# Multi-scale linear-attention block with layer norms and routed expert feed-forward

A Trainium2 kernel in raw Bass, and a series of changes to it. Each change is traced through the code, then its result is given.

The kernel processes eight samples of 256 channels on a 32 by 32 grid: a query/key/value projection, depthwise taps with a grouped product, linear attention, two norms and a routed feed-forward. `schedule()` builds one list, `ORDER`, which the tensor, scalar, GpSimd and sync engines walk in turn, while VectorE walks its own list of depthwise taps with small tasks at fixed positions. Most products go through two PSUM banks `wbk`, paired by `bank_filled` and `bank_drained`. A feed-forward tile goes from a bank through Gelu into one of four `hb` slots, is scaled and split into `gh` and `gl` by `gsplit`, and is accumulated into `acc` by `second`. Each step of `fill` can emit one `ffn`, the `gsplit` items that are ready, the `second` of the tile `LAG` places back, and one waiting `base` item.

## The inputs

The reference program's inputs, by name, type and shape:

~~~text
x: float32 [8, 256, 32, 32]
L0_conv_qkv_w: float32 [768, 256, 1, 1]
L0_conv_agg_dw_w: float32 [768, 1, 5, 5]
L0_conv_agg_pw_w: float32 [768, 8, 1, 1]
L0_conv_proj_w: float32 [256, 512, 1, 1]
L0_conv_bn_gamma: float32 [256]
L0_conv_bn_beta: float32 [256]
L0_conv_bn_mean: float32 [256]
L0_conv_bn_var: float32 [256]
L0_ffn_router_w: float32 [11, 256]
L0_ffn_W1: float32 [6, 256, 341]
L0_ffn_b1: float32 [6, 341]
L0_ffn_W2: float32 [6, 341, 256]
L0_ffn_b2: float32 [6, 256]
~~~

## The kernel

This version passes the check below. Parts that the changes do not touch are left out, as marked.

~~~python
import numpy as np
from contextlib import ExitStack
import concourse.bass as bass
from concourse import mybir
F32 = mybir.dt.float32
F16 = mybir.dt.float16
U32 = mybir.dt.uint32
ALU = mybir.AluOpType
ACT = mybir.ActivationFunctionType
AX_X = mybir.AxisListType.X
P = 128
B, C, HH, WW = 8, 256, 32, 32
T = HH * WW
CT = C // P
QKV = 3 * C
QT = QKV // P
DIM = 8
TAPS = 5
E, F = 6, 341
FT = (E * F + P - 1) // P
NP_ = 11
CH = 512
NCH = T // CH
TT = T // P
HG = P // DIM
RD = P + HG
WB = 2
GB = 4
LAG = 3
STEP = CH // 2
X_SCALE, W_SCALE, G_SCALE = 256.0, 64.0, 16.0
LN_C_EPS, LN_T_EPS, ATT_EPS, BN_EPS = 1e-6, 1e-5, 1e-15, 1e-5
CENTER = (TAPS // 2) * TAPS + TAPS // 2
LAST_TAP = CENTER + 1
BASE_TAPS = [CENTER + TAPS, CENTER - TAPS, CENTER - 1, CENTER + 2 * TAPS, CENTER - 2 * TAPS, CENTER - 2]
PAIRS = (1, 2, 0)
def base_taps(s, m):
    return (0 if m in (2, 3) else len(BASE_TAPS)) if s == 0 else 3
def tap_order(s, pair):
    skip = BASE_TAPS[:base_taps(s, 2 * pair)] + [CENTER, LAST_TAP]
    return [CENTER] + [t for t in range(TAPS * TAPS) if t not in skip] + [LAST_TAP, None]
def tap_ops(s):
    return [(pair, tap, m) for pair in PAIRS for tap in tap_order(s, pair) for m in (2 * pair, 2 * pair + 1)]
def schedule():
    o = []
    given = set()
    waiting = []
    stream = [(s, f) for s in range(B) for f in range(NCH * FT)]
    todo = list(stream)
    unsplit = []
    def give(*items, n=1):
        for it in items:
            o.append(it)
            given.add(it)
            if it[0] in BANKED and n > 1:
                base(n)
    def base(n):
        o.extend(waiting[:n])
        del waiting[:n]
    def rest():
        base(len(waiting))
    def add_base(s, a):
        waiting.extend(("base", s, m, i) for m in (a, a + 1) for i in range(base_taps(s, m)))
    def second(k):
        s, n = stream[k]
        give(("second", s, n))
        if n % FT == FT - 1:
            give(("final", s, n // FT))
    def fill(k):
        for _ in range(k):
            if todo and ("low", todo[0][0], 1, CT - 1) in given and (("exp", todo[0][0]) in given or todo[0][1] < 2):
                i = len(stream) - len(todo)
                give(("ffn",) + todo.pop(0))
                while unsplit and ("exp", unsplit[0][0]) in given:
                    give(("gsplit",) + unsplit.pop(0))
                unsplit.append(stream[i])
                if i >= LAG:
                    second(i - LAG)
            base(1)
    def left(s):
        return sum(it[0] == s for it in todo)
    def qkv(s, m):
        return [("qkv", s, m, ch) for ch in range(NCH)]
    def agg(s, m):
        return [("agg", s, m, ch) for ch in range(NCH)]
    def norm_in(s):
        return [[("squares", s, 0, 0)], [("squares", s, 0, 1), ("sums", s, 0)],
                [], [("stats", s, 0), ("rnorm", s, 0)], [],
                [("rbc", s, 0, 0), ("rbc", s, 0, 1)], [("apply", s, 0, 0)], [("apply", s, 0, 1)]]
    def norm_out(s):
        return [[("high", s, 0, 0)], [("low", s, 0, 0), ("high", s, 0, 1)], [("low", s, 0, 1)]]
    give(("squares", 0, 0, 0), ("squares", 0, 0, 1), ("sums", 0, 0), ("weights", 0), ("stats", 0, 0), ("rnorm", 0, 0), ("rbc", 0, 0, 0), ("rbc", 0, 0, 1), ("apply", 0, 0, 0),
         ("apply", 0, 0, 1), ("weights", 1), ("high", 0, 0, 0), ("low", 0, 0, 0), ("high", 0, 0, 1), ("low", 0, 0, 1))
    give(*[it for m in range(2, QT) for it in qkv(0, m)])
    add_base(0, 2)
    add_base(0, 4)
    for j in range(B + 1):
        d, c, a, f = j < B, j >= 1, j + 1 < B, j + 2 < B
        new, nxt = j - 1, j + 1
        n = 3 if j == 0 else 1
        if c:
            give(*agg(new, 0), *agg(new, 1))
            fill(1)
            for t in range(TT):
                give(("att", new, 1, t))
                if t == 3:
                    fill(1)
                    give(("scale", new, 1, 0))
            give(("scale", new, 1, 1))
        if j == 0:
            for group in norm_in(1)[:2]:
                give(*group)
        if d:
            give(*qkv(j, 0), *qkv(j, 1), n=n)
            add_base(j, 0)
            if j == 0:
                for group in norm_in(1)[2:]:
                    give(*group, n=n)
        out = norm_out(nxt) if a else [[], [], []]
        toks = [("tok", j, t) for t in range(TT)] if d else []
        if c:
            fill(2)
            give(*[("back", new, 1, ch, g) for ch in range(NCH) for g in range(2)])
            fill(1)
            give(("proj", new, 0, 0), *out[0], *toks[:2])
            give(("proj", new, 0, 1), *toks[2:4])
            give(("proj", new, 1, 0), *out[1], *toks[4:6])
            give(("proj", new, 1, 1), *toks[6:])
        else:
            give(*out[0], *out[1])
        if c:
            give(*out[2])
            fill(1 if d else 2)
            give(("squares", new, 1, 0), ("squares", new, 1, 1), ("sums", new, 1))
        else:
            give(*out[2], *toks, n=n)
        if d:
            give(("relu_q", j, 0))
            give(("kv", j, 0, 0), ("kv", j, 0, 1), n=n)
            give(("mask", j, 0), ("relu_q", j, 1))
        if c:
            fill(1)
            give(("stats", new, 1), ("rnorm", new, 1))
            fill(1)
        if d:
            give(*[("att", j, 0, t) for t in range(4)], n=n)
        if c:
            fill(1 if d else 2)
            give(("rbc", new, 1, 0), ("rbc", new, 1, 1), ("apply", new, 1, 0), ("apply", new, 1, 1))
        if d:
            give(("scale", j, 0, 0))
            give(*[("att", j, 0, t) for t in range(4, TT)], n=n)
        if c:
            give(("high", new, 1, 0))
            fill(1 if d else 2)
            give(("high", new, 1, 1))
        if d:
            give(("scale", j, 0, 1))
        if c:
            give(("low", new, 1, 0), ("low", new, 1, 1))
            if a:
                give(*qkv(nxt, 2))
            give(("logits", new))
        if d:
            give(*[("back", j, 0, ch, g) for ch in range(NCH) for g in range(2)], n=n)
        if c:
            if a:
                give(*qkv(nxt, 3))
            else:
                fill(1)
            fill(left(new - 1) + 2)
            give(("exp", new))
        rest() if j == 0 else None
        if d:
            give(*agg(j, 2), *agg(j, 3))
            if a and c:
                add_base(nxt, 2)
        if j == 0:
            give(*qkv(1, 2), *qkv(1, 3))
            add_base(1, 2)
        if d:
            for group in norm_in(j + 2) if f else [[]] * 4:
                give(*group)
                fill(1)
            fill(1)
            give(*agg(j, 4))
            fill(1)
            give(*agg(j, 5))
            fill(1)
            if a:
                for m in (4, 5):
                    for it in qkv(nxt, m):
                        give(it)
                        fill(1)
                add_base(nxt, 4)
            else:
                fill(4)
            give(("kv", j, 1, 0))
            fill(2)
            give(("kv", j, 1, 1))
            fill(1)
            give(("mask", j, 1))
            while left(new) > KEEP and new >= 0:
                fill(1)
            if j == 0:
                rest()
    k = len(stream)
    fill(k)
    rest()
    give(("gsplit",) + stream[-1])
    for i in range(k - LAG, k):
        second(i)
    return o
KEEP = 9
BANKED = ("qkv", "agg", "kv", "stats", "rbc", "att", "back", "proj", "tok", "logits", "ffn")
ORDER = schedule()
FILL = {it: n for n, it in enumerate([it for it in ORDER if it[0] in BANKED])}
BASE_NO = {it[1:]: n + 1 for n, it in enumerate([it for it in ORDER if it[0] == "base"])}
def taps_before(s, pair):
    done = sum(len(tap_ops(i)) for i in range(s))
    return done + sum(2 * len(tap_order(s, p)) for p in PAIRS[:PAIRS.index(pair)])
def taps_done(s, pair):
    return taps_before(s, pair) + 2 * len(tap_order(s, pair))
def norm_before():
    runs = [(it[1], it[2]) for it in ORDER if it[0] == "squares" and it[3] == 0]
    return dict(zip(runs[1:], runs))
def sum_b_before():
    users, prev, table = {}, {}, {}
    for it in ORDER:
        if it[0] == "proj":
            prev, slots = dict(users), [it[3]]
        elif it[0] == "final":
            prev, slots = dict(users), range(CT)
        else:
            continue
        for m in slots:
# ... lines 237 to 239 left out
NORM_BEFORE = norm_before()
SUM_B_BEFORE = sum_b_before()
def build(nc, x, w_qkv, w_dw, w_pw, w_proj, bn, bn_rows, w_router, w1, b1, w2, b2, parts, out):
    with ExitStack() as ctx:
        def sb(name, shape, dt=F32):
            return ctx.enter_context(nc.sbuf_tensor(name, shape, dt))
        def sem(name):
            return ctx.enter_context(nc.semaphore(name))
# ... lines 248 to 281 left out
        sum_b = sb("sum_b", [P, 2, CH])
        hb = sb("hb", [P, GB, CH])
        gh, gl = (sb(n, [P, GB, CH], F16) for n in ("gh", "gl"))
        st = [sb(f"st{i}", [P, 2, TT]) for i in range(2)]
        sv = [sb(f"sv{i}", [P, 4, TT]) for i in range(2)]
# ... lines 287 to 304 left out
        dacc = ctx.enter_context(nc.psum_tensor("dacc", [P, 2, T], F32))
        acc = ctx.enter_context(nc.psum_tensor("acc", [P, CT, CH], F32))
        wbk = [ctx.enter_context(nc.psum_tensor(f"wbk{i}", [P, CH], F32)) for i in range(WB)]
# ... lines 308 to 348 left out
        g_scaled = sem("g_scaled")
        g_low = sem("g_low")
        summed_up = sem("summed_up")
        acc_drained = sem("acc_drained")
        out_made = sem("out_made")
# ... lines 354 to 356 left out
        NB = CT * NCH
        ROUTE = 13
        block = ctx.enter_context(nc.Block())
        def drained(it):
            return FILL[it] + 1
        def clip(tap):
            dy, dx = tap // TAPS - TAPS // 2, tap % TAPS - TAPS // 2
            oy, iy, ny = max(0, -dy), max(0, dy), HH - abs(dy)
            ox, ix, nx = max(0, -dx), max(0, dx), WW - abs(dx)
            return (slice(oy, oy + ny), slice(ox, ox + nx)), (slice(iy, iy + ny), slice(ix, ix + nx))
        @block.sync
        def _(sp):
# ... lines 369 to 388 left out
            for it in ORDER:
# ... lines 390 to 393 left out
                elif it[0] == "final":
# ... lines 395 to 397 left out
                    sp.dma_start(out[s, :, c * CH:(c + 1) * CH].rearrange("(k p) n -> p k n", p=P),
                                 yr[:, :, c * CH:(c + 1) * CH]).then_inc(out_stored, 16)
                    if c == NCH - 1 and s + 2 < B:
                        sp.wait_ge(out_stored, (s + 1) * (16 * NCH))
                        sp.dma_start(yr[:], x[s + 2].rearrange("(k p) n -> p k n", p=P)).then_inc(yr_loaded, 16)
            sp.wait_ge(out_stored, B * NCH * 16)
        @block.tensor
        def _(pe):
# ... lines 406 to 420 left out
            pe.wait_ge(q_centred, 4)
            pe.wait_ge(consts_made, 1)
            def split_product(dst, wh, wl, dh, dl, m, c):
                parts = [(w, d, k) for w, d in ((wh, dh), (wh, dl), (wl, dh)) for k in range(CT)]
                for i, (w, d, k) in enumerate(parts):
                    last = nc.tensor.matmul(dst, w[:, k, m * P:(m + 1) * P], d[:, k, c * CH:(c + 1) * CH],
                                            start=(i == 0), stop=(i == len(parts) - 1))
                return last
            def second(s, f):
                c, t = f // FT, f % FT
                pe.wait_ge(g_low, s * (NCH * FT) + (f + 1))
                for m in range(CT):
                    if t == 0 and s + c > 0:
                        pe.wait_ge(acc_drained, (s * NCH + c - 1) * CT + (m + 1))
                    for i, (w, d) in enumerate(((w2h, gh), (w2h, gl), (w2l, gh))):
                        last = nc.tensor.matmul(acc[:, m, :], w[:, t, m * P:(m + 1) * P], d[:, f % GB, :],
                                                start=(t == 0 and i == 0), stop=(t == FT - 1 and i == 2),
                                                skip_group_check=True)
                if t == FT - 1:
                    last.then_inc(summed_up, 1)
            for it in ORDER:
                what, s = it[:2]
                if what == "second":
                    second(s, it[2])
                    continue
                if what not in BANKED:
                    continue
                n = FILL[it]
                if n >= WB:
                    pe.wait_ge(bank_drained, n - WB + 1)
                b = wbk[n % WB]
                if what == "qkv":
                    m, c = it[2:]
                    if m == 2 and c == 0:
                        pe.wait_ge(low_made[0], s * 2 + 2)
                        if s == 0:
                            pe.wait_ge(q_split, 1)
                    last = split_product(b[:], wqh, wql, xh, xl, m, c)
                elif what == "agg":
# ... lines 460 to 464 left out
                    if m < 2:
                        last = nc.tensor.matmul(b[:], pw[:, m, :], dwo[:, m, c * CH:(c + 1) * CH],
                                                start=True, stop=True)
                    else:
                        for i in range(CH // P):
                            o = c * CH + i * P
                            last = nc.tensor.matmul(b[:, i * P:(i + 1) * P], dwo[:, m, o:o + P], pw[:, m, :],
                                                    start=True, stop=True)
                elif what == "tok":
                    t = it[2]
                    if t == 0:
                        pe.wait_ge(bank_drained, drained(("qkv", s, 5, NCH - 1)))
                    for i in range(4):
                        last = nc.tensor.transpose(b[:, i * P:(i + 1) * P], qkvs[:, 2 + i, t * P:(t + 1) * P], ident[:])
                elif what == "kv":
                    h, g = it[2:]
                    if g == 0:
                        pe.wait_ge(bank_drained, drained(("agg", s, 5, NCH - 1) if h else ("tok", s, TT - 1)))
                    for t in range(TT):
                        last = nc.tensor.matmul(b[:, 0:P + 1], kt[:, t, g, :], vt[:, t, g, 0:P + 1],
                                                start=(t == 0), stop=(t == TT - 1))
                elif what == "att":
                    h, t = it[2:]
                    if t == 0:
                        pe.wait_ge(kvm_made[h], s * 4 + 4)
                        if h == 0:
                            pe.wait_ge(q_relued, s * 2 + 2)
                        else:
                            pe.wait_ge(bank_drained, drained(("agg", s, 1, NCH - 1)))
                    for g in range(2):
                        last = nc.tensor.matmul(b[:, g * RD:(g + 1) * RD], qr[:, g, t * P:(t + 1) * P],
                                                kvm[:, g, :], start=True, stop=True)
                elif what == "back":
                    h, c, g = it[2:]
                    if g == 0:
# ... lines 500 to 502 left out
                elif what == "proj":
                    c, m = it[2:]
                    if m == 0:
                        pe.wait_ge(bank_drained, drained(("back", s, 1, c, 1)))
                    for k in range(2 * CT):
                        last = nc.tensor.matmul(b[:], wp[:, k, m * P:(m + 1) * P],
                                                (ac, qr)[k // CT][:, k % CT, c * CH:(c + 1) * CH],
                                                start=(k == 0), stop=(k == 2 * CT - 1))
                elif what == "stats":
                    L = it[2]
                    for q in range(2):
                        pe.wait_ge(summed[L], s * 2 + (q + 1))
                        data = rb[:, :] if q == 0 else nrm[:, 0, :]
                        for t in range(TT):
                            last = nc.tensor.matmul(b[:, q * STEP + t:q * STEP + t + P], data[:, t * P:(t + 1) * P],
                                                    mean_w[:], start=True, stop=True)
                elif what == "rbc":
# ... lines 520 to 522 left out
                    for t in range(c * (CH // P), (c + 1) * (CH // P)):
                        o = (t - c * (CH // P)) * P
                        last = nc.tensor.matmul(b[:, o:o + P], sv[L][:, 3, t:t + 1].to_broadcast([P, P]), spread[:],
                                                start=True, stop=True)
                elif what == "logits":
                    pe.wait_ge(high_made[1], s * 2 + 2)
                    for k in range(CT):
# ... lines 530 to 538 left out
        def _(act):
            act.wait_ge(consts_made, 1)
            def sum_b_free(it, m):
                prev = SUM_B_BEFORE[it[:2] + (it[2], m, it[0])]
                if prev:
                    act.wait_ge(y_made if prev[0] == "proj" else out_made, prev[1] * NB + prev[2] * CT + m + 1)
            for it in ORDER:
                what, s = it[:2]
                if what == "weights":
                    if s == 0:
                        act.wait_ge(q_centred, 4)
                        nc.scalar.activation(wqh[:], wqr, ACT.Copy, scale=W_SCALE).then_inc(q_high, 1)
                        act.wait_ge(setup_dve, 2)
                        nc.scalar.activation(bnr[:, 1, :], bnr[:, 1, :], ACT.Sqrt).then_inc(bn_root, 1)
                        nc.scalar.activation(bnc[:, 3, :], bnc[:, 3, :], ACT.Sqrt).then_inc(bn_root, 1)
                    else:
                        act.wait_ge(w1_centred, 4)
                        nc.scalar.activation(w1h[:], w1r, ACT.Copy, scale=W_SCALE).then_inc(w_high, 1)
                        act.wait_ge(w2_loaded, 32)
                        for i in range(2):
                            nc.scalar.activation(w2h[:, i * (FT // 2):(i + 1) * (FT // 2)], w2r[i], ACT.Copy,
                                                 scale=W_SCALE).then_inc(w_high, 1)
                    continue
                if what == "base":
# ... lines 563 to 565 left out
                    if i == 0:
                        if s == 0:
                            act.wait_ge(weights_ready, 1)
                        act.wait_ge(bank_drained, drained(("qkv", s, m, NCH - 1)))
                        (oy, ox), (iy, ix) = clip(BASE_TAPS[0])
                        d3 = dwo[:, m, :].rearrange("p (y x) -> p y x", x=WW)
                        ins = nc.scalar.activation(d3[:, oy, :], x3[:, iy, :], ACT.Copy, scale=w)
                    else:
                        if BASE_NO[s, m, i] > 2:
                            act.wait_ge(tap_added, BASE_NO[s, m, i] - 2)
                        ins = nc.scalar.activation(tapb[:, i % 2, :], qkvs[:, m, :], ACT.Copy, scale=w)
                    ins.then_inc(tap_scaled, 1)
                    continue
                if what == "high":
                    L, m = it[2:]
                    act.wait_ge(normed[L], s * 2 + (m + 1))
                    if L == 0:
                        nc.scalar.activation(xh[:, m, :], nrm[:, m, :], ACT.Copy).then_inc(high_made[0], 1)
                    else:
                        nc.scalar.activation(ths[s % 2][:, m, :], nrm[:, m, :], ACT.Copy,
                                             accum_out=us[:, m:m + 1]).then_inc(high_made[1], 1)
                    continue
                if what == "gsplit":
                    f = it[2]
                    if f == 0:
                        act.wait_ge(route, s * ROUTE + ROUTE)
                    act.wait_ge(bank_drained, drained(("ffn", s, f)))
                    w = ewg[s % 2][:, f % FT:f % FT + 1]
                    nc.scalar.activation(gh[:, f % GB, :], hb[:, f % GB, :], ACT.Copy, scale=w).then_inc(g_high, 1)
                    nc.scalar.activation(hb[:, f % GB, :], hb[:, f % GB, :], ACT.Copy, scale=w).then_inc(g_scaled, 1)
                    continue
                if what == "squares":
                    L, m = it[2:]
                    if m == 0:
                        if L == 0:
                            act.wait_ge(x_loaded, s * 16 + 16)
                        else:
                            act.wait_ge(y_made, s * NB + NB)
                        if (s, L) in NORM_BEFORE:
                            ps, pL = NORM_BEFORE[s, L]
                            act.wait_ge(low_made[pL], ps * 2 + 2)
                    nc.scalar.activation(nrm[:, m, :], (xa, yrs[s % 2])[L][:, m, :], ACT.Square
                                         ).then_inc(squared[L], 1)
                    continue
                if what == "relu_q":
                    g = it[2]
                    act.wait_ge(bank_drained, drained(("qkv", s, g, NCH - 1)))
                    nc.scalar.activation(qr[:, g, :], qkvs[:, g, :], ACT.Relu).then_inc(q_relued, 1)
                    continue
                if what == "exp":
                    act.wait_ge(max_made, s + 1)
                    nc.scalar.activation(ex[:, 0:NP_], lg[:, 0:NP_], ACT.Exp, bias=rt[:, 0:1],
                                         accum_out=rt[:, 1:2]).then_inc(exp_made, 1)
                    nc.scalar.activation(rt[:, 2:4], mx[:, 0:2], ACT.Exp, bias=rt[:, 0:1]).then_inc(exp_made, 1)
                    continue
                if what == "final":
                    c = it[2]
                    act.wait_ge(summed_up, s * NCH + (c + 1))
                    for m in range(CT):
                        sum_b_free(it, m)
                        nc.scalar.activation(sum_b[:, m, :], acc[:, m, :], ACT.Identity,
                                             scale=1.0 / (W_SCALE * G_SCALE),
                                             bias=obs[s % 2][:, m:m + 1]).then_inc(acc_drained, 1)
                    continue
                if what not in BANKED:
                    continue
                n = FILL[it]
                act.wait_ge(bank_filled, n + 1)
                b = wbk[n % WB]
                if what == "qkv":
                    m, c = it[2:]
                    if c == 0 and m % 2 == 0 and s > 0:
                        act.wait_ge(taps, taps_done(s - 1, m // 2))
                        if m == 0:
                            act.wait_ge(q_relued, s * 2)
                    last = nc.scalar.activation(qkvs[:, m, c * CH:(c + 1) * CH], b[:], ACT.Copy,
                                                scale=1.0 / (X_SCALE * W_SCALE))
                elif what == "agg":
# ... lines 644 to 648 left out
                    elif m < 4:
                        last = nc.scalar.activation(kt[:, tl, m - 2, :], bt, ACT.Relu)
                    else:
                        last = nc.scalar.activation(vt[:, tl, m - 4, 0:P], bt, ACT.Copy)
                elif what == "tok":
# ... lines 654 to 659 left out
                elif what == "att":
                    t = it[3]
                    bt = b[:, 0:2 * RD].rearrange("p (g n) -> p g n", g=2)
                    nc.scalar.activation(kt[:, t, :, :], bt[:, :, 0:P], ACT.Copy)
                    last = nc.scalar.activation(den[:, t, :, :], bt[:, :, P:RD], ACT.Copy, bias=ATT_EPS)
                elif what == "back":
                    h, c, g = it[2:]
                    last = nc.scalar.activation((ac, qr)[h][:, g, c * CH:(c + 1) * CH], b[:], ACT.Copy)
                elif what == "proj":
                    sum_b_free(it, it[3])
                    last = nc.scalar.activation(sum_b[:, it[3], :], b[:], ACT.Identity, bias=pbias[:, it[3]:it[3] + 1])
                elif what == "stats":
                    bt = b[:].rearrange("p (q n) -> p q n", n=STEP)
                    last = nc.scalar.activation(st[it[2]][:], bt[:, :, 0:TT], ACT.Copy)
                elif what == "rbc":
                    L, c = it[2:]
                    last = nc.scalar.activation(rb[:, c * CH:(c + 1) * CH], b[:], ACT.Copy)
                elif what == "logits":
                    last = nc.scalar.activation(lg[:, 0:NP_], b[:, 0:NP_], ACT.Copy, scale=1.0 / (T * X_SCALE))
                elif what == "ffn":
                    f = it[2]
                    last = nc.scalar.activation(hb[:, f % GB, :], b[:], ACT.Gelu, bias=b1s[:, f % FT:f % FT + 1],
                                                scale=1.0 / (X_SCALE * W_SCALE))
                last.then_inc(bank_drained, 1)
        @block.gpsimd
        def _(pool):
            chain = [0]
            def after(ins):
                chain[0] += 1
                ins.then_inc(setup_pool, 1)
                pool.wait_ge(setup_pool, chain[0])
            nc.gpsimd.memset(mean_w[:], 1.0 / C).then_inc(mean_made, 1)
            after(nc.gpsimd.memset(ident[:], 0.0))
            after(nc.gpsimd.affine_select(out=ident[:], in_=ident[:], compare_op=ALU.not_equal, fill=1.0, base=0,
                                          pattern=[[-1, P]], channel_multiplier=1))
            for tile, w in ((blk[:].rearrange("p (h i) -> p h i", i=DIM), DIM), (hm[:].unsqueeze(2), 1)):
                after(nc.gpsimd.memset(tile, 1.0))
                after(nc.gpsimd.affine_select(out=tile, in_=tile, compare_op=ALU.is_ge, fill=0.0, base=0,
                                              pattern=[[-DIM, HG], [0, w]], channel_multiplier=1))
                after(nc.gpsimd.affine_select(out=tile, in_=tile, compare_op=ALU.is_ge, fill=0.0, base=DIM - 1,
                                              pattern=[[DIM, HG], [0, w]], channel_multiplier=-1))
            after(nc.gpsimd.memset(spread[:], 0.0))
            after(nc.gpsimd.affine_select(out=spread[:], in_=spread[:], compare_op=ALU.not_equal, fill=X_SCALE, base=0,
                                          pattern=[[-1, P]], channel_multiplier=1))
            after(nc.gpsimd.memset(mhalf[:], -0.5))
# ... lines 705 to 709 left out
            def norm_sums(s, L):
                src = (xa, yrs[s % 2])[L]
                if L == 0:
                    pool.wait_ge(x_loaded, s * 16 + 16)
                else:
                    pool.wait_ge(y_made, s * NB + NB)
                nc.gpsimd.tensor_tensor(rb[:, :], src[:, 0, :], src[:, 1, :], ALU.add).then_inc(summed[L], 1)
                pool.wait_ge(squared[L], s * 2 + 2)
                nc.gpsimd.tensor_tensor(nrm[:, 0, :], nrm[:, 0, :], nrm[:, 1, :], ALU.add).then_inc(summed[L], 1)
            def norm_scale(s, L):
                pool.wait_ge(bank_drained, drained(("stats", s, L)))
                m, q = st[L][:, 0, :], st[L][:, 1, :]
                nc.gpsimd.tensor_tensor(sv[L][:, 0, :], m, m, ALU.mult).then_inc(ln_chain[L], 1)
                pool.wait_ge(ln_chain[L], s * 4 + 1)
                nc.gpsimd.tensor_tensor(sv[L][:, 1, :], q, sv[L][:, 0, :], ALU.subtract).then_inc(ln_chain[L], 1)
                pool.wait_ge(ln_chain[L], s * 4 + 2)
                pool.sem_inc(pool_gate, 1)
                nc.gpsimd.tensor_scalar(sv[L][:, 2, :], sv[L][:, 1, :], 1.0, (LN_C_EPS, LN_T_EPS)[L], ALU.mult, ALU.add
                                        ).then_inc(ln_chain[L], 1)
                pool.wait_ge(ln_chain[L], s * 4 + 3)
                nc.gpsimd.tensor_tensor(sv[L][:, 3, :], sv[L][:, 2, :], mhalf[:], ALU.pow).then_inc(ln_chain[L], 1)
            def norm_apply(s, L, m):
                src = (xa, yrs[s % 2])[L]
                pool.wait_ge(bank_drained, drained(("rbc", s, L, NCH - 1)))
                nc.gpsimd.tensor_tensor(nrm[:, m, :], src[:, m, :], rb[:, :], ALU.mult).then_inc(normed[L], 1)
            def lows(s, L, m):
                high, low = ((xh, xl), (ths[s % 2], tls[s % 2]))[L]
                pool.wait_ge(high_made[L], s * 2 + (m + 1))
                nc.gpsimd.tensor_tensor(low[:, m, :], nrm[:, m, :], high[:, m, :], ALU.subtract
                                        ).then_inc(low_made[L], 1)
            def mask_kv(s, h):
                pool.wait_ge(bank_drained, drained(("kv", s, h, 1)))
                pool.sem_inc(pool_gate, 1)
                for g in range(2):
                    nc.gpsimd.tensor_tensor(kvm[:, g, 0:P], kvr[:, g, 0:P], blk[:], ALU.mult).then_inc(kvm_made[h], 1)
                    nc.gpsimd.tensor_scalar(kvm[:, g, P:RD], hm[:], kvr[:, g, P:P + 1], 0.0, ALU.mult, ALU.add
                                            ).then_inc(kvm_made[h], 1)
            def scale_att(s, h, c):
                pool.wait_ge(rden_made[h], s * 2 + (c + 1))
                tl = slice(c * (CH // P), (c + 1) * (CH // P))
                v = kt[:, tl].rearrange("p t g (h i) -> p (t g h) i", i=DIM)
                r = den[:, tl].rearrange("p t g h -> p (t g h)").unsqueeze(2).to_broadcast([P, CH // P * 2 * HG, DIM])
                nc.gpsimd.tensor_tensor(v, v, r, ALU.mult).then_inc(att_scaled[h], 1)
            for it in ORDER:
# ... lines 754 to 756 left out
                elif what == "base":
                    m, i = it[2:]
                    no = BASE_NO[s, m, i]
                    pool.wait_ge(tap_scaled, no)
                    d3 = dwo[:, m, :].rearrange("p (y x) -> p y x", x=WW)
                    if i == 0:
                        pool.sem_inc(pool_gate, 1)
                        ins = nc.gpsimd.memset(d3[:, HH - 1:HH, :], 0.0)
                    else:
                        pool.wait_ge(tap_added, no - 1)
                        (oy, ox), (iy, ix) = clip(BASE_TAPS[i])
                        t3 = tapb[:, i % 2, :].rearrange("p (y x) -> p y x", x=WW)
                        ins = nc.gpsimd.tensor_tensor(d3[:, oy, ox], d3[:, oy, ox], t3[:, iy, ix], ALU.add)
                    ins.then_inc(tap_added, 1)
                elif what == "low":
                    lows(s, *it[2:])
                elif what == "rnorm":
                    norm_scale(s, it[2])
                elif what == "apply":
# ... lines 776 to 793 left out
                elif what == "gsplit":
                    f = it[2]
                    no = s * (NCH * FT) + (f + 1)
                    pool.wait_ge(g_scaled, no)
                    nc.gpsimd.tensor_tensor(gl[:, f % GB, :], hb[:, f % GB, :], gh[:, f % GB, :], ALU.subtract
                                            ).then_inc(g_low, 1)
        @block.vector
        def _(dve):
# ... lines 802 to 844 left out
            def rden_task(s, h, c):
                dve.wait_ge(bank_drained, drained(("att", s, h, (c + 1) * (CH // P) - 1)))
                tl = slice(c * (CH // P), (c + 1) * (CH // P))
                nc.vector.reciprocal(den[:, tl], den[:, tl]).then_inc(rden_made[h], 1)
            def max_task(s):
                dve.wait_ge(bank_drained, drained(("logits", s)))
                dve.sem_inc(dve_gate, 1)
                nc.vector.max(mx[:], lg[:]).then_inc(route, 1)
                dve.wait_ge(route, s * ROUTE + 1)
                dve.sem_inc(dve_gate, 1)
                nc.vector.max_index(ix[:], mx[:], lg[:]).then_inc(route, 1)
                nc.vector.tensor_scalar(rt[:, 0:1], mx[:, 0:1], -1.0, None, ALU.mult).then_inc(max_made, 1)
# ... lines 857 to 890 left out
            def small_task(what, s):
                if what[0] == "rden":
                    rden_task(s, what[1], what[2])
                elif what[0] == "max":
                    max_task(s)
                else:
                    route_task(s)
                    ew_task(s, s % 2)
            OF_LAST = {16: ("rden", 1, 0), 21: ("rden", 1, 1), 76: ("max",), 84: ("route",)}
            OF_THIS = {62: ("rden", 0, 0), 68: ("rden", 0, 1)}
            for s in range(B + 1):
# ... lines 902 to 905 left out
                for n, (pair, tap, m) in enumerate(tap_ops(s)):
                    if n in OF_LAST and s > 0:
                        small_task(OF_LAST[n], s - 1)
                    if n in OF_THIS:
                        small_task(OF_THIS[n], s)
                    no = taps_before(s, PAIRS[0]) + n
                    a3 = dacc[:, m % 2, :].rearrange("p (y x) -> p y x", x=WW)
                    o3 = dwo[:, m, :].rearrange("p (y x) -> p y x", x=WW)
                    i3 = qkvs[:, m, :].rearrange("p (y x) -> p y x", x=WW)
                    if no > 1:
                        dve.wait_ge(taps, no - 1)
                    if tap is None:
                        ins = nc.vector.tensor_copy(o3[:, :, WW - 1:WW], a3[:, :, WW - 1:WW])
                    elif tap == CENTER:
                        w = dww[:, m, tap:tap + 1]
                        if base_taps(s, m):
                            dve.wait_ge(tap_added, BASE_NO[s, m, base_taps(s, m) - 1])
                            ins = nc.vector.scalar_tensor_tensor(out=dacc[:, m % 2, :], in0=qkvs[:, m, :], scalar=w,
                                                                 in1=dwo[:, m, :], op0=ALU.mult, op1=ALU.add)
                        else:
                            dve.wait_ge(bank_drained, drained(("qkv", s, m, NCH - 1)))
                            ins = nc.vector.tensor_scalar(dacc[:, m % 2, :], qkvs[:, m, :], w, None, ALU.mult)
                    else:
                        (oy, ox), (jy, jx) = clip(tap)
                        dst = o3 if tap == LAST_TAP else a3
                        ins = nc.vector.scalar_tensor_tensor(
                            out=dst[:, oy, ox], in0=i3[:, jy, jx], scalar=dww[:, m, tap:tap + 1],
# ... lines 933 to 949 left out
def kernel(x, L0_conv_qkv_w, L0_conv_agg_dw_w, L0_conv_agg_pw_w, L0_conv_proj_w, L0_conv_bn_gamma, L0_conv_bn_beta,
# ... lines 951 to 953 left out
    def by_part(a):
        a = np.asarray(a)
        return a.reshape(C // DIM, 3, DIM, -1).transpose(1, 0, 2, 3).reshape(QKV, -1)
# ... lines 957 to 981 left out
    args = [nc.dram_tensor(n, a.shape, F32, kind="ExternalInput").ap() for n, a in arrays.items()]
    out = nc.dram_tensor("out", (B, C, T), F32, kind="ExternalOutput").ap()
# ... lines 984 to 987 left out
~~~

## The check

Each version is built for the chip and then run in the instruction-level simulator with its race detector on. The run must end, and the outputs must be finite and agree with the reference within bounds. A version can fail by a data race (a PSUM bank conflict among them), a semaphore race, a deadlock, NaN or inf, wrong values, a read of memory that it has not written, or a refusal by the build. The simulator fills memory that was never written with NaN and refuses most reads of bytes that still belong to an earlier tile.

## Change 1, to the kernel above

~~~diff
--- before.py
+++ after.py
@@ -678,6 +678,9 @@
                     last = nc.scalar.activation(lg[:, 0:NP_], b[:, 0:NP_], ACT.Copy, scale=1.0 / (T * X_SCALE))
                 elif what == "ffn":
                     f = it[2]
+                    no = s * (NCH * FT) + f
+                    if no >= GB:
+                        act.wait_ge(g_low, no - GB + 1)
                     last = nc.scalar.activation(hb[:, f % GB, :], b[:], ACT.Gelu, bias=b1s[:, f % FT:f % FT + 1],
                                                 scale=1.0 / (X_SCALE * W_SCALE))
                 last.then_inc(bank_drained, 1)
~~~

The change makes the scalar engine wait on `g_low`, from the fifth `ffn` tile onward, before Gelu writes `hb[:, f % GB, :]`. Two things are to be checked: whether the threshold `no - GB + 1` covers the GpSimd subtract that last read that `hb` slot, and whether the `gsplit` that raises `g_low` that far always precedes the waiting `ffn` in `ORDER`.

`NCH * FT` is 2 × 16, so `no` numbers the tiles 0 to 255 in stream order, and with `GB = 4` tile i shares its `hb` slot with tile i − 4. The last reader of that slot is the subtract in `gsplit`, which runs behind `pool.wait_ge(g_scaled, no)` and carries the `g_low` increment. One increment per tile puts `g_low` at i − 3 when subtract i − 4 is complete. `no - GB + 1` is i − 3, so Gelu starts only after that read.

`fill` emits `gsplit` i − 4 no later than the step of `ffn` i − 2: one step after its own `ffn`, or two where `f` is 0 and `exp` was missing. With `LAG = 3`, the step of `ffn` i − 1 ends with `second` i − 4, where PE waits for `g_low` to reach i − 3 before it fills the bank of `ffn` i. Gelu stands behind `act.wait_ge(bank_filled, n + 1)` for that bank. The new wait is already met when it is reached, so it cannot block.

Verdict: it passes the check.

Result: the version passed the check.

## Change 2, on top of change 1

~~~diff
--- before.py
+++ after.py
@@ -26,7 +26,7 @@
 RD = P + HG
 WB = 2
 GB = 4
-LAG = 3
+LAG = 4
 STEP = CH // 2
 X_SCALE, W_SCALE, G_SCALE = 256.0, 64.0, 16.0
 LN_C_EPS, LN_T_EPS, ATT_EPS, BN_EPS = 1e-6, 1e-5, 1e-15, 1e-5
@@ -85,7 +85,7 @@
         return [("agg", s, m, ch) for ch in range(NCH)]
     def norm_in(s):
         return [[("squares", s, 0, 0)], [("squares", s, 0, 1), ("sums", s, 0)],
-                [], [("stats", s, 0), ("rnorm", s, 0)], [],
+                [], [("stats", s, 0), ("rnorm", s, 0)], [], [],
                 [("rbc", s, 0, 0), ("rbc", s, 0, 1)], [("apply", s, 0, 0)], [("apply", s, 0, 1)]]
     def norm_out(s):
         return [[("high", s, 0, 0)], [("low", s, 0, 0), ("high", s, 0, 1)], [("low", s, 0, 1)]]
@@ -103,8 +103,9 @@
             fill(1)
             for t in range(TT):
                 give(("att", new, 1, t))
+                if t in (2, 5):
+                    fill(1)
                 if t == 3:
-                    fill(1)
                     give(("scale", new, 1, 0))
             give(("scale", new, 1, 1))
         if j == 0:
@@ -119,8 +120,10 @@
         out = norm_out(nxt) if a else [[], [], []]
         toks = [("tok", j, t) for t in range(TT)] if d else []
         if c:
-            fill(2)
-            give(*[("back", new, 1, ch, g) for ch in range(NCH) for g in range(2)])
+            fill(1)
+            give(("back", new, 1, 0, 0), ("back", new, 1, 0, 1))
+            fill(1)
+            give(("back", new, 1, 1, 0), ("back", new, 1, 1, 1))
             fill(1)
             give(("proj", new, 0, 0), *out[0], *toks[:2])
             give(("proj", new, 0, 1), *toks[2:4])
@@ -160,10 +163,10 @@
             give(("low", new, 1, 0), ("low", new, 1, 1))
             if a:
                 give(*qkv(nxt, 2))
-            give(("logits", new))
         if d:
             give(*[("back", j, 0, ch, g) for ch in range(NCH) for g in range(2)], n=n)
         if c:
+            give(("logits", new))
             if a:
                 give(*qkv(nxt, 3))
             else:
@@ -179,7 +182,7 @@
             give(*qkv(1, 2), *qkv(1, 3))
             add_base(1, 2)
         if d:
-            for group in norm_in(j + 2) if f else [[]] * 4:
+            for group in norm_in(j + 2) if f else [[]] * 5:
                 give(*group)
                 fill(1)
             fill(1)
~~~

The change raises `LAG` to 4, redistributes the `fill` calls, splits the second-half `back` items by chunk and moves `logits` after the first-half `back`. Two things are to be checked: whether every `gsplit`, the last included, is ordered after the `second` that read the `gh` slot it overwrites, and whether `logits` still precedes everything that waits on `max_made`.

`gsplit` k overwrites `gh` slot k % 4, last read by `second` k − 4. Its own wait ties it to PE through drains that stand behind `bank_filled`. Inside `fill`, the step of `ffn` k ends with `second` k − 4, and `gsplit` k follows `ffn` k + 1. Matmuls complete in program order (the Trainium skill, "PSUM — Partial Sum Buffer"), so the drain of `ffn` k + 1 covers that `second`.

Tile 255 has no next `ffn`; `give(("gsplit",) + stream[-1])` emits it after `rest()`. `second` 251 comes after `ffn` 255, so `act.wait_ge(bank_drained, drained(("ffn", s, f)))` proves PE only through `ffn` 255. Four of the six matmuls of `second` 251 read `gh` slot 251 % 4 = 3, and the Copy for tile 255 writes slot 3 unordered against them. `gl` slot 3 has the same gap, but its write waits for `g_scaled`, raised after the `gh` write.

`logits` still precedes `exp`, and on VectorE `max` at 76 follows `rden` at 62 and 68. The `gh` write is a data race.

Verdict: it fails with a data race.

Result: the version failed with a data race.

~~~text
RaceCondition: Single-core race (core 0)
WRITE(gh) without proper synchronization with prior op READ(gh) which is PE instruction #5478, but this WRITE is only synchronized with PE instructions through #5472.
Prior Instruction I-6934 :  PE Matmult out=[dt.float32@acc_set+512:[[1024, 128], [1, 512]]] in=[dt.float16@gh_set+1536:[[2048, 128], [1, 512]], dt.float16@w2l_set+2944:[[4096, 128], [1, 128]]] start_tensor_calc=False stop_tensor_calc=False tile_size=(128, 128) tile_position=(0, 0) 
Current Instruction I-10461 : ACT Activation wait:S[bank_drained]>=824 out=[dt.float16@gh_set+1536:[[2048, 128], [1, 512]]] in=[dt.float32@hb_set+1536:[[2048, 128], [1, 512]], 0, dt.float32@ewg1_set+15:[[22, 128], [1, 1]], 0] func=ActivationFunctionType.Copy  update:S[g_high]++1
~~~

## Change 3, on top of change 1

This one passes the check and is taken as given; some later changes start from it.

~~~diff
--- before.py
+++ after.py
@@ -26,7 +26,7 @@
 RD = P + HG
 WB = 2
 GB = 4
-LAG = 3
+LAG = 4
 STEP = CH // 2
 X_SCALE, W_SCALE, G_SCALE = 256.0, 64.0, 16.0
 LN_C_EPS, LN_T_EPS, ATT_EPS, BN_EPS = 1e-6, 1e-5, 1e-15, 1e-5
@@ -85,7 +85,7 @@
         return [("agg", s, m, ch) for ch in range(NCH)]
     def norm_in(s):
         return [[("squares", s, 0, 0)], [("squares", s, 0, 1), ("sums", s, 0)],
-                [], [("stats", s, 0), ("rnorm", s, 0)], [],
+                [], [("stats", s, 0), ("rnorm", s, 0)], [], [],
                 [("rbc", s, 0, 0), ("rbc", s, 0, 1)], [("apply", s, 0, 0)], [("apply", s, 0, 1)]]
     def norm_out(s):
         return [[("high", s, 0, 0)], [("low", s, 0, 0), ("high", s, 0, 1)], [("low", s, 0, 1)]]
@@ -103,8 +103,9 @@
             fill(1)
             for t in range(TT):
                 give(("att", new, 1, t))
+                if t in (2, 5):
+                    fill(1)
                 if t == 3:
-                    fill(1)
                     give(("scale", new, 1, 0))
             give(("scale", new, 1, 1))
         if j == 0:
@@ -160,10 +161,10 @@
             give(("low", new, 1, 0), ("low", new, 1, 1))
             if a:
                 give(*qkv(nxt, 2))
-            give(("logits", new))
         if d:
             give(*[("back", j, 0, ch, g) for ch in range(NCH) for g in range(2)], n=n)
         if c:
+            give(("logits", new))
             if a:
                 give(*qkv(nxt, 3))
             else:
@@ -179,7 +180,7 @@
             give(*qkv(1, 2), *qkv(1, 3))
             add_base(1, 2)
         if d:
-            for group in norm_in(j + 2) if f else [[]] * 4:
+            for group in norm_in(j + 2) if f else [[]] * 5:
                 give(*group)
                 fill(1)
             fill(1)
@@ -436,8 +437,7 @@
                         last = nc.tensor.matmul(acc[:, m, :], w[:, t, m * P:(m + 1) * P], d[:, f % GB, :],
                                                 start=(t == 0 and i == 0), stop=(t == FT - 1 and i == 2),
                                                 skip_group_check=True)
-                if t == FT - 1:
-                    last.then_inc(summed_up, 1)
+                last.then_inc(summed_up, 1)
             for it in ORDER:
                 what, s = it[:2]
                 if what == "second":
@@ -590,6 +590,9 @@
                     if f == 0:
                         act.wait_ge(route, s * ROUTE + ROUTE)
                     act.wait_ge(bank_drained, drained(("ffn", s, f)))
+                    no = s * (NCH * FT) + f
+                    if no >= GB:
+                        act.wait_ge(summed_up, no - GB + 1)
                     w = ewg[s % 2][:, f % FT:f % FT + 1]
                     nc.scalar.activation(gh[:, f % GB, :], hb[:, f % GB, :], ACT.Copy, scale=w).then_inc(g_high, 1)
                     nc.scalar.activation(hb[:, f % GB, :], hb[:, f % GB, :], ACT.Copy, scale=w).then_inc(g_scaled, 1)
@@ -620,7 +623,7 @@
                     continue
                 if what == "final":
                     c = it[2]
-                    act.wait_ge(summed_up, s * NCH + (c + 1))
+                    act.wait_ge(summed_up, (s * NCH + c + 1) * FT)
                     for m in range(CT):
                         sum_b_free(it, m)
                         nc.scalar.activation(sum_b[:, m, :], acc[:, m, :], ACT.Identity,
~~~

## Change 4, on top of change 1

~~~diff
--- before.py
+++ after.py
@@ -85,7 +85,7 @@
         return [("agg", s, m, ch) for ch in range(NCH)]
     def norm_in(s):
         return [[("squares", s, 0, 0)], [("squares", s, 0, 1), ("sums", s, 0)],
-                [], [("stats", s, 0), ("rnorm", s, 0)], [],
+                [], [("stats", s, 0), ("rnorm", s, 0)], [], [],
                 [("rbc", s, 0, 0), ("rbc", s, 0, 1)], [("apply", s, 0, 0)], [("apply", s, 0, 1)]]
     def norm_out(s):
         return [[("high", s, 0, 0)], [("low", s, 0, 0), ("high", s, 0, 1)], [("low", s, 0, 1)]]
@@ -103,8 +103,9 @@
             fill(1)
             for t in range(TT):
                 give(("att", new, 1, t))
+                if t in (2, 5):
+                    fill(1)
                 if t == 3:
-                    fill(1)
                     give(("scale", new, 1, 0))
             give(("scale", new, 1, 1))
         if j == 0:
@@ -160,10 +161,10 @@
             give(("low", new, 1, 0), ("low", new, 1, 1))
             if a:
                 give(*qkv(nxt, 2))
-            give(("logits", new))
         if d:
             give(*[("back", j, 0, ch, g) for ch in range(NCH) for g in range(2)], n=n)
         if c:
+            give(("logits", new))
             if a:
                 give(*qkv(nxt, 3))
             else:
@@ -179,7 +180,7 @@
             give(*qkv(1, 2), *qkv(1, 3))
             add_base(1, 2)
         if d:
-            for group in norm_in(j + 2) if f else [[]] * 4:
+            for group in norm_in(j + 2) if f else [[]] * 5:
                 give(*group)
                 fill(1)
             fill(1)
@@ -590,6 +591,9 @@
                     if f == 0:
                         act.wait_ge(route, s * ROUTE + ROUTE)
                     act.wait_ge(bank_drained, drained(("ffn", s, f)))
+                    no = s * (NCH * FT) + f
+                    if no >= GB:
+                        act.wait_ge(summed_up, no - GB + 1)
                     w = ewg[s % 2][:, f % FT:f % FT + 1]
                     nc.scalar.activation(gh[:, f % GB, :], hb[:, f % GB, :], ACT.Copy, scale=w).then_inc(g_high, 1)
                     nc.scalar.activation(hb[:, f % GB, :], hb[:, f % GB, :], ACT.Copy, scale=w).then_inc(g_scaled, 1)
@@ -678,9 +682,6 @@
                     last = nc.scalar.activation(lg[:, 0:NP_], b[:, 0:NP_], ACT.Copy, scale=1.0 / (T * X_SCALE))
                 elif what == "ffn":
                     f = it[2]
-                    no = s * (NCH * FT) + f
-                    if no >= GB:
-                        act.wait_ge(g_low, no - GB + 1)
                     last = nc.scalar.activation(hb[:, f % GB, :], b[:], ACT.Gelu, bias=b1s[:, f % FT:f % FT + 1],
                                                 scale=1.0 / (X_SCALE * W_SCALE))
                 last.then_inc(bank_drained, 1)
~~~

The change shifts `fill` and `logits` positions, removes the `g_low` wait before Gelu and adds a `summed_up` wait in `gsplit`. Two things are to be checked: whether `summed_up`, as `second` increments it, can reach `no - GB + 1` when `gsplit` waits for it, and whether the GpSimd read of an `hb` slot is still ordered before the Gelu that overwrites it.

`second` raises `summed_up` only under `if t == FT - 1:`, and `FT` is 16, so the first increment comes with tile 15. The first `gsplit` with `no >= GB` is tile 4, where `no - GB + 1` is 1. The scalar engine therefore stops ahead of the `gh` write of tile 4 until `second` 15 has run. That `second` waits for `g_low` to reach 16. `g_low` grows by one per GpSimd subtract, and the fifth subtract waits for `g_scaled` to reach 5. The fifth `g_scaled` increment belongs to the second activation of `gsplit` 4, behind the stopped wait. The scalar engine waits for PE, PE for GpSimd, and GpSimd for the scalar engine; `summed_up` stays at 0 and `g_low` at 4.

At the `hb` place, `LAG` is 3, so PE passes `second` i − 4, with `g_low` at i − 3, before it fills the bank of `ffn` i. Gelu waits for that fill through `bank_filled`, so the slot stays ordered. The circle at `summed_up` deadlocks the kernel.

Verdict: it deadlocks.

Result: the version deadlocked.

~~~text
DeadlockException: Deadlock detected!
simulate(): machine quiescent with 34 timeline(s) still parked — deadlock:
  core 0 I-10784: parked on SemWait { wait: SyncWait { sync_type: semaphore, id: 150, ant_name: Some("g_scaled"), wait_mode: sem_ge_imm, wait_value: Some(5), wait_reg: None }, receive_overhead_ns: 35 }
  core 0 I-10786: parked on DeviceAcquire { device: Engine { engine: Pool, component: WAIT_STAGE }, role: OTHER, parts: DeviceParts { mask: 65535, mode: 0 } }
  core 0 I-12736: parked on SemWait { wait: SyncWait { sync_type: semaphore, id: 137, ant_name: Some("tap_added"), wait_mode: sem_ge_imm, wait_value: Some(48), wait_reg: None }, receive_overhead_ns: 7 }
  core 0 I-12738: parked on DeviceAcquire { device: Engine { engine: DVE, component: WAIT_STAGE }, role: OTHER, parts: DeviceParts { mask: 65535, mode: 0 } }
[cut]
~~~

## Change 5, on top of change 3

~~~diff
--- before.py
+++ after.py
@@ -26,7 +26,7 @@
 RD = P + HG
 WB = 2
 GB = 4
-LAG = 4
+LAG = 3
 STEP = CH // 2
 X_SCALE, W_SCALE, G_SCALE = 256.0, 64.0, 16.0
 LN_C_EPS, LN_T_EPS, ATT_EPS, BN_EPS = 1e-6, 1e-5, 1e-15, 1e-5
@@ -120,8 +120,10 @@
         out = norm_out(nxt) if a else [[], [], []]
         toks = [("tok", j, t) for t in range(TT)] if d else []
         if c:
-            fill(2)
-            give(*[("back", new, 1, ch, g) for ch in range(NCH) for g in range(2)])
+            fill(1)
+            give(("back", new, 1, 0, 0), ("back", new, 1, 0, 1))
+            fill(1)
+            give(("back", new, 1, 1, 0), ("back", new, 1, 1, 1))
             fill(1)
             give(("proj", new, 0, 0), *out[0], *toks[:2])
             give(("proj", new, 0, 1), *toks[2:4])
@@ -161,10 +163,10 @@
             give(("low", new, 1, 0), ("low", new, 1, 1))
             if a:
                 give(*qkv(nxt, 2))
+            give(("logits", new))
         if d:
             give(*[("back", j, 0, ch, g) for ch in range(NCH) for g in range(2)], n=n)
         if c:
-            give(("logits", new))
             if a:
                 give(*qkv(nxt, 3))
             else:
@@ -590,9 +592,6 @@
                     if f == 0:
                         act.wait_ge(route, s * ROUTE + ROUTE)
                     act.wait_ge(bank_drained, drained(("ffn", s, f)))
-                    no = s * (NCH * FT) + f
-                    if no >= GB:
-                        act.wait_ge(summed_up, no - GB + 1)
                     w = ewg[s % 2][:, f % FT:f % FT + 1]
                     nc.scalar.activation(gh[:, f % GB, :], hb[:, f % GB, :], ACT.Copy, scale=w).then_inc(g_high, 1)
                     nc.scalar.activation(hb[:, f % GB, :], hb[:, f % GB, :], ACT.Copy, scale=w).then_inc(g_scaled, 1)
~~~

The change returns `LAG` to 3, drops the `summed_up` wait from `gsplit`, splits the second-half `back` items by chunk and puts `logits` back before the first-half `back`. Two things are to be checked: whether the remaining waits order each `second` before the `gsplit` that overwrites its `gh` slot, and whether `final` still waits for the right count of per-`second` `summed_up` increments.

`gsplit` k overwrites the `gh` slot that `second` k − 4 read. With `LAG = 3`, the step of `ffn` k − 1 ends with `second` k − 4, so its six matmuls stand ahead of the fill of `ffn` k on PE. `gsplit` k waits for `drained(("ffn", s, f))`, and that drain stands behind `act.wait_ge(bank_filled, n + 1)`. The Trainium skill, in "PSUM — Partial Sum Buffer", states that matmuls complete in program order, so the fill covers the earlier reads. Tile 255, given after `rest()`, is included: `second` 251 lies in the step of `ffn` 254. The `gl` write follows `g_scaled`, raised behind the same waits.

`second` still raises `summed_up` once per tile, on the matmul with `m` 1 and `i` 2, after both accumulators are written. `final` of chunk c needs tiles 0 to 32s + 16c + 15, which is 32s + 16c + 16 increments, and `(s * NCH + c + 1) * FT` gives that number. The moved `logits` remains after the `low` items and ahead of `exp`.

Verdict: it passes the check.

Result: the version passed the check.

## Change 6, on top of change 3

~~~diff
--- before.py
+++ after.py
@@ -120,8 +120,10 @@
         out = norm_out(nxt) if a else [[], [], []]
         toks = [("tok", j, t) for t in range(TT)] if d else []
         if c:
-            fill(2)
-            give(*[("back", new, 1, ch, g) for ch in range(NCH) for g in range(2)])
+            fill(1)
+            give(("back", new, 1, 0, 0), ("back", new, 1, 0, 1))
+            fill(1)
+            give(("back", new, 1, 1, 0), ("back", new, 1, 1, 1))
             fill(1)
             give(("proj", new, 0, 0), *out[0], *toks[:2])
             give(("proj", new, 0, 1), *toks[2:4])
@@ -161,10 +163,10 @@
             give(("low", new, 1, 0), ("low", new, 1, 1))
             if a:
                 give(*qkv(nxt, 2))
+            give(("logits", new))
         if d:
             give(*[("back", j, 0, ch, g) for ch in range(NCH) for g in range(2)], n=n)
         if c:
-            give(("logits", new))
             if a:
                 give(*qkv(nxt, 3))
             else:
~~~

The change puts one `fill` between the two chunks of second-half `back` items and moves `logits` ahead of the first-half `back` items. Two things are to be checked: whether each `gsplit` wait on `summed_up` is met by a `second` earlier in `ORDER`, and whether `logits` at its new place follows the `high` items that it waits for.

`second` raises `summed_up` once per tile, and `gsplit` k waits for k − 3, the increment of `second` k − 4. With `LAG = 4` that `second` is emitted in the step of `ffn` k, while `gsplit` k is emitted in a later step, or after `rest()` for tile 255. Moving a `fill` call between the `back` chunks leaves the sequence inside the stream alone, because `todo`, `unsplit` and `second(i - LAG)` advance together. `second` k − 4 itself waits only for `gsplit` k − 4 and an earlier `final`. Each wait is met from earlier in `ORDER`.

Ahead of the new place stand `high` for both halves, then `give(("low", new, 1, 0), ("low", new, 1, 1))`, then `qkv(nxt, 2)`. PE waits for `high_made[1]` at `s * 2 + 2`, which is two increments per sample, both from those `high` items. The `low` subtracts wait only on the same semaphore. On VectorE, `max` stands at 76, after the `rden` tasks at 62 and 68, so the `back` items now behind `logits` need nothing from it. `exp` still follows `logits`.

Verdict: it passes the check.

Result: the version passed the check.

## Change 7, on top of change 3

~~~diff
--- before.py
+++ after.py
@@ -120,8 +120,10 @@
         out = norm_out(nxt) if a else [[], [], []]
         toks = [("tok", j, t) for t in range(TT)] if d else []
         if c:
-            fill(2)
-            give(*[("back", new, 1, ch, g) for ch in range(NCH) for g in range(2)])
+            fill(1)
+            give(("back", new, 1, 0, 0), ("back", new, 1, 0, 1))
+            fill(1)
+            give(("back", new, 1, 1, 0), ("back", new, 1, 1, 1))
             fill(1)
             give(("proj", new, 0, 0), *out[0], *toks[:2])
             give(("proj", new, 0, 1), *toks[2:4])
@@ -180,7 +182,7 @@
             give(*qkv(1, 2), *qkv(1, 3))
             add_base(1, 2)
         if d:
-            for group in norm_in(j + 2) if f else [[]] * 5:
+            for group in norm_in(j + 2) if f else [[]] * 4:
                 give(*group)
                 fill(1)
             fill(1)
~~~

The change puts one `fill` between the two chunks of second-half `back` items and shortens the empty group list, used when no `norm_in` remains, to four. Two things are to be checked: whether every `base` item is still emitted before work that depends on its `tap_added` count, and whether each `gsplit` waits on `summed_up` for a `second` already placed in `ORDER`.

VectorE needs `tap_added` at the `CENTER` taps, and each step of `fill` calls `base(1)`, whether or not a tile is ready. The shortened list serves j = 6 and 7. In each of these, at least ten steps lie between `add_base(j, 0)` and `agg(j, 2)`, enough for the six items queued there. At j = 6, `add_base(nxt, 2)` queues six, and 4 + 1 + 1 + 1 + 4 = 11 steps follow before `add_base(nxt, 4)` queues six more. At least three steps remain in that pass, and three more come early in j = 7, after `agg` and at `t in (2, 5)`. Sample 7's `m` 2 and 3 items are out before `scale` needs `rden` at tap 16, and its `m` 4 and 5 items before `scale` needs tap 62.

`gsplit` k waits for `summed_up` at k − 3, raised by `second` k − 4. With `LAG = 4` that `second` is emitted in the step of `ffn` k, and `gsplit` k follows in a later step, or after `rest()` for tile 255. The stream order is the same wherever a `fill` stands.

Verdict: it passes the check.

Result: the version passed the check.

## Change 8, on top of change 3

~~~diff
--- before.py
+++ after.py
@@ -103,9 +103,8 @@
             fill(1)
             for t in range(TT):
                 give(("att", new, 1, t))
-                if t in (2, 5):
+                if t == 3:
                     fill(1)
-                if t == 3:
                     give(("scale", new, 1, 0))
             give(("scale", new, 1, 1))
         if j == 0:
@@ -120,8 +119,10 @@
         out = norm_out(nxt) if a else [[], [], []]
         toks = [("tok", j, t) for t in range(TT)] if d else []
         if c:
-            fill(2)
-            give(*[("back", new, 1, ch, g) for ch in range(NCH) for g in range(2)])
+            fill(1)
+            give(("back", new, 1, 0, 0), ("back", new, 1, 0, 1))
+            fill(1)
+            give(("back", new, 1, 1, 0), ("back", new, 1, 1, 1))
             fill(1)
             give(("proj", new, 0, 0), *out[0], *toks[:2])
             give(("proj", new, 0, 1), *toks[2:4])
~~~

The change replaces the two `fill` calls among second-half `att` items with one at `t == 3` and puts a `fill` between the two `back` chunks. Two things are to be checked: whether the `g_low` and `summed_up` waits in the moved items are met by items earlier in `ORDER`, and whether the remaining `fill` calls emit each `base` item before work that needs its `tap_added` count.

The moved steps emit `ffn` i, `gsplit` i − 1 and `second` i − 4. Gelu waits for `g_low` at i − 3, from `gsplit` i − 4, emitted no later than the step of `ffn` i − 2. `gsplit` i − 1 waits for `summed_up` at i − 4, from `second` i − 5 in the step of `ffn` i − 1. `second` i − 4 needs that same `g_low` count. All sources are earlier in `ORDER`, wherever the `fill` calls stand.

From sample 2 on, `add_base(nxt, 4)` queues six items near the end of a pass, and at least three steps follow there. The next pass takes one step after `agg` and one at `t == 3`, which leaves at most one item when `add_base(j, 0)` queues six. Seven steps come before `scale` waits on `rden` at tap 62, so that one item is out and the `CENTER` waits at taps 46 and 47 are met. At least ten steps come before `agg(j, 2)`, against at most seven items, so the queue is empty there. The six items of `add_base(nxt, 2)` then have at least 12 steps in the same pass. Those of sample 1's `m` 2 to 5 items that still wait at the end of the first pass are flushed by `rest()`.

Verdict: it passes the check.

Result: the version passed the check.
